# A change to a kernel

A Trainium2 kernel in raw Bass. Each change is traced through the code before it is run; then its result is given, and at the end why.

## The inputs

The reference program's inputs, by name, type and shape:

~~~text
L0_attn_x: float32 [4, 1024, 128]
L0_attn_conv_w: float32 [3, 128]
L0_attn_W_bc: float32 [128, 32]
L0_attn_b_bc: float32 [32]
L0_attn_W_dt: float32 [128, 8]
L0_attn_b_dt: float32 [8]
L0_attn_W_dtp: float32 [8, 128]
L0_attn_b_dtp: float32 [128]
L0_attn_A_log: float32 [128, 16]
L0_attn_Dcoeff: float32 [128]
L0_ffn_w_gate: float32 [352, 128]
L0_ffn_w_up: float32 [352, 128]
L0_ffn_w_down: float32 [128, 352]
~~~

## The kernel

This version passes the check below. Parts that the changes do not touch are left out, as marked.

~~~python
import concourse.bass as bass
from concourse import mybir
from contextlib import ExitStack
fp32 = mybir.dt.float32
bf16 = mybir.dt.bfloat16
u16 = mybir.dt.uint16
ALU = mybir.AluOpType
ACT = mybir.ActivationFunctionType
AX = mybir.AxisListType
BATCH, LENGTH, D = 4, 1024, 128
N = 16
RANK = 8
INNER = 352
UNIT = 512
UNITS = BATCH * LENGTH // UNIT
TILES = UNIT // 128
# ... lines 17 to 21 left out
BLOCK = 16
# ... lines 23 to 43 left out
AT = {
# ... lines 45 to 48 left out
    "act variance": 10, "act y": 11, "act x square": 7, "act h square": 7, "dve db": (15, 3, 7, 11), "pool dtx": 1,
    "dve tiles": (GROUPS, GROUPS, GROUPS + 1, GROUPS + 1),
    "dve x quant": {0: (4, False), 1: (5, True), 2: (5, False), 5: (9, False)},
    "dve h quant": {0: (1, False), 1: (4, False), 2: (5, True), 5: (8, False)}, "pool x norm": 3, "pool xq": 8,
    "pool h norm": 4, "pool h sum": 13, "pool h codes": 15, "pool hq": GROUPS,
# ... lines 54 to 64 left out
POOL_CODES = 2
# ... lines 66 to 73 left out
    def at(self, each, more=0):
        return self.first * each + more
# ... lines 76 to 87 left out
class Order:
# ... lines 89 to 92 left out
    def mark(self, instruction):
        self.n += 1
        return instruction.then_inc(self.semaphore, 1)
# ... lines 96 to 101 left out
def build(nc, x, conv_w, w_bc, b_bc, w_dt, b_dt, w_dtp, b_dtp, a_log, dcoeff, w_gate, w_up, w_down, out):
# ... lines 103 to 106 left out
    with ctx:
# ... lines 108 to 136 left out
        WCOLS = 2 * 3 * D + INNER
# ... lines 138 to 157 left out
        xq = sb("xq", [128, TILES, D])
# ... lines 159 to 164 left out
        class Quant:
            def __init__(self, blocks, rows):
                self.amax, self.scale, self.inv = blocks
                self.norm, self.magic, self.square = rows
# ... lines 169 to 176 left out
        qh = quant_buffers("qh", TILES * INNER)
# ... lines 178 to 198 left out
        ps_b = pb("ps_b", [128, UNIT])
        ps_y = pb("ps_y", [128, UNIT])
        ps_prep = pb("ps_prep", [128, UNIT])
        ps_f1 = pb("ps_f1", [128, 512])
        ps_f2 = pb("ps_f2", [128, 512])
        def tail_quant(i, norm):
            return Quant([tail_amax[:, i, :, 0:TAIL_PAIR], tail_blocks[:, i, 0, :], tail_blocks[:, i, 1, :]],
                         [norm, tail_magic[:, i, 0:INNER // 2].bitcast(bf16), tail_square[:, i, :, 0:TAIL_LINE]])
        def lines(t):
            return t.rearrange("p (a k) -> p a k", k=TAIL_LINE)
        near_gate = (ps_f1, ps_b, ps_decay[2], ps_f1)
        near_up = (ps_f2, ps_decay[0], ps_decay[1], ps_f2)
        last_r, last_r_twin, last_x_norm, last_scale = ps_decay[0], ps_y, ps_b, ps_y[:, 0:TILES * D // BLOCK]
        last_gate = (ps_f1, ps_b, ps_y, ps_decay[0])
        last_up = (ps_f2, ps_decay[2], ps_f2, ps_decay[2])
        last_turn = (ps_decay[1], ps_decay[2], ps_decay[2], ps_decay[1])
        last_order = (0, 1, 3, 2)
        last_down = (ps_f1, ps_f2, ps_y, ps_decay[0])
# ... lines 217 to 228 left out
        def gate_bank(f, i):
            return near_gate[i] if f.first == UNITS - 2 else (ps_f1, ps_f2)[i % 2]
        def up_bank(f, i):
            return near_up[i] if f.first == UNITS - 2 else (ps_f1, ps_f2)[i % 2]
# ... lines 233 to 275 left out
        end_y = sem("end_y")
        rstd_done = [sem(f"rstd_done{n}") for n in range(2)]
# ... lines 278 to 318 left out
        h_sum_done = sem("h_sum_done")
# ... lines 320 to 399 left out
        def _(act):
# ... lines 401 to 418 left out
            def head(a):
                act.wait_ge(prep_mm, 1)
                nc.scalar.activation(x_feat[0][:, 1:UNIT + 1], ps_prep[:], ACT.Copy).then_inc(prep_evac, PREP_EVAC)
# ... lines 422 to 427 left out
                for n in range(STATES):
                    rows = slice(n * E, (n + 1) * E)
# ... lines 430 to 434 left out
                nc.scalar.activation(dtx[:, 0, :], ps_prep[:], ACT.Softplus, bias=bz[:]).then_inc(dt_out, 1)
# ... lines 436 to 451 left out
            def setup_weights(slot):
                if slot == 7:
# ... lines 454 to 456 left out
                    nc.scalar.activation(up_t[:], ps_f2[:, 0:INNER], ACT.Copy, scale=CODE_SCALE).then_inc(wt_taken, 1)
# ... lines 458 to 462 left out
            def x_of(a, o):
# ... lines 464 to 466 left out
                nc.scalar.activation(x_feat[o][:, 1:UNIT + 1], ps_prep[:], ACT.Copy).then_inc(prep_evac, 1)
            def u_of(a, o):
# ... lines 469 to 471 left out
                nc.scalar.activation(u_feat[o][:], ps_prep[:], ACT.Silu).then_inc(u_done, 1)
            def dt_of(a):
# ... lines 474 to 477 left out
                nc.scalar.activation(dtx[:, 0, :], ps_prep[:], ACT.Softplus, bias=bz[:]).then_inc(dt_out, 1)
            def c_of(a, o, m):
# ... lines 480 to 482 left out
                nc.scalar.activation(c_rep[o][:, m, :], ps_prep[:], ACT.Identity,
# ... lines 484 to 503 left out
            def variance(u, n, tile, out=None):
                if u.beyond(1):
                    act.wait_ge(rstd_done[n], u.at(1))
# ... lines 507 to 510 left out
            def rstd_of(u, n):
# ... lines 512 to 515 left out
                nc.scalar.activation(rstd[:], log_var[:], ACT.Exp, scale=-0.5).then_inc(rstd_done[n], 1)
# ... lines 517 to 529 left out
            def x1_of(f):
                act.wait_ge(rstd_done[0], f.at(1, 1))
# ... lines 532 to 537 left out
            def square_x(f, norm):
# ... lines 539 to 541 left out
                nc.scalar.activation(x_square[:, 0:TILES * D // BLOCK, 0:BLOCK], blocked(norm[:]), ACT.Square,
                                     scale=SQUARE_SCALE).then_inc(x_square_done, 1)
            def square_h(g):
                act.wait_ge(h_norm_done, g.at(1, 1))
                nc.scalar.activation(qh.magic[:], qh.norm[:], ACT.Square, scale=SQUARE_SCALE).then_inc(h_square_done, 1)
# ... lines 547 to 559 left out
            def normalised(h, o, tile, n=1, uses=0):
                act.wait_ge(rstd_done[n], h.at(1, 1 + uses))
# ... lines 562 to 567 left out
            def step(b, a, s, f, g, h, p):
                first = not s.beyond(1)
                for k in range(GROUPS):
# ... lines 571 to 587 left out
                    if f is not None and k == AT["act x square"]:
                        square_x(f, qx.norm)
                    if g is not None and k == AT["act h square"]:
                        square_h(g)
                    if h is not None:
                        down(h, 1 - p, k, ps_f2, True)
# ... lines 594 to 603 left out
            def tail(f, g, h, p):
# ... lines 605 to 611 left out
                def square(i):
                    if i in in_bank:
                        act.wait_ge(end_norm, in_bank.index(i) + 1)
                    else:
                        act.wait_ge(last_norm, i)
                    nc.scalar.activation(last_q[i].square, lines(last_q[i].norm), ACT.Square,
                                         scale=SQUARE_SCALE).then_inc(last_square[i], 1)
                def evacuate(i):
                    act.wait_ge(last_turned, last_order.index(i) + 1)
                    nc.scalar.activation(tail_hq_t[:, i, :], last_turn[i][:, 0:3 * 128], ACT.Copy).then_inc(last_evac, 1)
                def y_of_last(i):
                    return last_down[i][:, 0:D]
                def variance_of_last(i):
                    act.wait_ge(last_down_mm, last_order.index(i) + 1)
                    act.wait_ge(rstd_done[0], f.at(1, 1))
                    nc.scalar.activation(squares[0][:, i], y_of_last(i), ACT.Square, scale=D ** -0.5,
                                         accum_out=norm_bufs[0][0][:, i:i + 1]).then_inc(last_var, 1)
                def finish(n):
                    var, log_var, rstd = (t[:, 2 * n:2 * n + 2] for t in norm_bufs[0])
                    act.wait_ge(last_var, 2 * n + 2)
                    nc.scalar.activation(log_var, var, ACT.Ln, bias=eps[:, 0:1]).then_inc(last_ln, 1)
                    act.wait_ge(last_ln, n + 1)
                    nc.scalar.activation(rstd, log_var, ACT.Exp, scale=-0.5).then_inc(last_rstd, 1)
                    act.wait_ge(last_rstd, n + 1)
                    if n == 0:
                        act.wait_ge(stored[p], f.nth(16))
                    for j in range(2 * n, 2 * n + 2):
                        last = nc.scalar.activation(y_out[p][:, j * D:(j + 1) * D], y_of_last(j), ACT.Copy,
                                                    scale=norm_bufs[0][2][:, j:j + 1])
                    last.then_inc(last_y, 1)
                gate(g, NEAR["act tiles"] + 2)
                gate(g, NEAR["act tiles"] + 3)
                act.wait_ge(sum_done, f.at(SETS, SETS))
                nc.scalar.activation(r_feat[:], ps_y[:], ACT.Copy).then_inc(res_done, 1)
                act.wait_ge(last_r_mm, 2)
                variance(f, 0, r_of_last)
                square_x(f, last_x_norm)
                down(h, p, AT["act hq"], ps_prep)
                down(h, p, AT["act hq"] + 1, ps_decay[2])
                down(h, p, AT["act hq"] + 2, ps_prep)
                act.wait_ge(rstd_done[0], f.at(1, 1))
                act.wait_ge(down_mm, f.at(4, 4 - 4 * X1))
                for i in range(TILES):
                    last = nc.scalar.activation(x1[f.first % X1][:, i, :], r_of_last(i), ACT.Copy,
                                                scale=norm_bufs[0][2][:, i:i + 1])
                last.then_inc(x1_done, 1)
                half = TILES * INNER // 2
                act.wait_ge(h_norm_done, g.at(1, 1))
                nc.scalar.activation(qh.magic[:, 0:half], qh.norm[:, 0:half], ACT.Square,
                                     scale=SQUARE_SCALE).then_inc(h_square_done, 1)
                act.wait_ge(last_x_mm, 1)
                nc.scalar.activation(xq_t[:], last_r[:], ACT.Copy).then_inc(xq_evac, 1)
                nc.scalar.activation(qh.magic[:, half:2 * half], qh.norm[:, half:2 * half], ACT.Square,
                                     scale=SQUARE_SCALE).then_inc(h_square_done, 1)
                for i in range(TILES):
                    silu(i)
                square(0)
                tables(EXP_LN)
                square(1)
                down(g, 1 - p, AT["act hq"], ps_b)
                down(g, 1 - p, AT["act hq"] + 1, ps_y)
# ... lines 673 to 686 stand in the diff
                finish(1)
            head(Unit(0))
            run(step, tail)
        @block.gpsimd
        def _(pool):
            nc.gpsimd.memset(ident[:], 0.0).then_inc(masks, 1)
            pool.wait_ge(masks, 1)
            nc.gpsimd.affine_select(out=ident[:], in_=ident[:], compare_op=ALU.not_equal, fill=1.0, base=0,
                                    pattern=[[-1, 128]], channel_multiplier=1).then_inc(masks, 1)
            nc.gpsimd.memset(power[:], -0.5).then_inc(masks, 1)
            nc.gpsimd.memset(eps[:], EPS).then_inc(masks, 1)
            pool.wait_ge(masks, 4)
            order_x, order_h = Order(pool, x_code_order, POOL_CODES), Order(pool, h_code_order, POOL_CODES)
            def times_c(s, j, p):
                pool.wait_ge(scan_done, s.at(GROUPS, 2 * j + 2))
                if j % SET_PAIRS == 0 and not s.beyond(1):
                    pool.wait_ge(head_c_done, j // SET_PAIRS + 1)
                elif j == 0:
                    pool.wait_ge(prep_evac, s.at(PREP_EVAC, PREP_EVAC))
                if j % SET_PAIRS == 0 and (s.beyond(1) or j >= PRODUCTS):
                    pool.wait_ge(sum_done, s.at(SETS, (j - PRODUCTS) // SET_PAIRS + 1))
                nc.gpsimd.tensor_tensor(in_turn(product[:, j % PRODUCTS]), in_turn(groups(s, 2 * j, 2)),
                                        in_turn(over(c_rep[p][:, j // SET_PAIRS, :], 2)),
                                        ALU.mult).then_inc(product_done, 1)
            def dtx_of(a, o):
                pool.wait_ge(dt_out, a.at(1, 1))
                for c in range(QUADS):
                    pool.wait_ge(dt_in[c], a.at(16 * STATES))
                nc.gpsimd.tensor_tensor(dtx[:, 1, :], dtx[:, 0, :], x_feat[o][:, 1:UNIT + 1], ALU.mult).then_inc(dtx_done, 1)
            def norm_of(f):
                var, var_eps, rstd = norm_bufs[0]
                pool.wait_ge(var_done[0], f.at(1, 1))
                nc.gpsimd.tensor_tensor(var_eps[:], var[:], eps[:], ALU.add).then_inc(norm_order, 1)
                pool.wait_ge(norm_order, 1)
                nc.gpsimd.tensor_tensor(rstd[:], var_eps[:], power[:], ALU.pow).then_inc(rstd_done[0], 1)
            def code_sum(order, u, b, width, magic_done):
                order.unit(u)
                pool.wait_ge(magic_done, u.at(1, 1))
                order.mark(nc.gpsimd.tensor_tensor(b.norm[:, 0:width], b.norm[:, 0:width], b.magic[:, 0:width], ALU.add))
            def code_sub(order, b, width):
                order.need()
                order.mark(nc.gpsimd.tensor_tensor(b.magic[:, 0:width], b.norm[:, 0:width], b.magic[:, 0:width],
                                                   ALU.subtract))
            def gate(f, slot):
                if slot == AT["pool x norm"]:
                    pool.wait_ge(x_inv_done, f.at(1, 1))
                    nc.gpsimd.tensor_tensor(blocked(qx.norm[:]), blocked(flat(x1[f.first % X1][:])),
                                            spread_out(qx.inv[:, 0:TILES * D // BLOCK]), ALU.mult).then_inc(x_norm_done, 1)
                if slot == AT["pool xq"]:
                    code_sum(order_x, f, qx, TILES * D, x_magic_done)
                    code_sub(order_x, qx, TILES * D)
                    order_x.need()
                    if f.beyond(1):
                        pool.wait_ge(gate_mm, f.at(2 + TILES, 2 - 2 - TILES))
                    nc.gpsimd.tensor_tensor(blocked(flat(xq[:])), blocked(qx.magic[:, 0:TILES * D]),
                                            spread_out(qx.scale[:, 0:TILES * D // BLOCK]), ALU.mult).then_inc(xq_done, 1)
            def quant(g, slot):
                if slot == AT["pool h norm"]:
                    pool.wait_ge(h_inv_done, g.at(1, 1))
                    nc.gpsimd.tensor_tensor(blocked(qh.norm[:]), blocked(flat(hidden[:])),
                                            spread_out(qh.inv[:]), ALU.mult).then_inc(h_norm_done, 1)
                if slot == AT["pool h sum"]:
                    code_sum(order_h, g, qh, TILES * INNER, h_magic_done)
                if slot == AT["pool h codes"]:
                    code_sub(order_h, qh, TILES * INNER)
                if slot == AT["pool hq"]:
                    order_h.need()
                    if g.beyond(1):
                        pool.wait_ge(down_mm, g.at(4, -1))
                    nc.gpsimd.tensor_tensor(blocked(flat(hq[:])), blocked(qh.magic[:]),
                                            spread_out(qh.scale[:]), ALU.mult).then_inc(hq_done, 1)
            def step(b, a, s, f, g, h, p):
                for k in range(GROUPS):
                    if a is not None and k == prep_places(a)["pool dtx"]:
                        dtx_of(a, 1 - p)
                    if s is not None and k % 2 and (a is not None or k < GROUPS - QUADS):
                        times_c(s, k // 2, p)
                    if g is not None:
                        quant(g, k)
                    if a is None and k == GROUPS - 1 and AT["pool hq"] >= GROUPS:
                        quant(g, AT["pool hq"])
                    if h is not None:
                        quant(h, k + GROUPS)
                    if f is not None:
                        gate(f, k)
            def tail(f, g, h, p):
                def normalise(i):
                    pool.wait_ge(last_inv, i)
                    nc.gpsimd.tensor_tensor(blocked(last_q[i].norm), blocked(hidden[:, i, :]),
                                            spread_out(last_q[i].inv), ALU.mult).then_inc(last_norm, 1)
                def code(i):
                    q = last_q[i]
                    order_last.unit(Unit(i - 1))
                    pool.wait_ge(last_magic, i)
                    order_last.mark(nc.gpsimd.tensor_tensor(q.norm, q.norm, q.magic, ALU.add))
                    order_last.need()
                    order_last.mark(nc.gpsimd.tensor_tensor(q.magic, q.norm, q.magic, ALU.subtract))
                    order_last.need()
                    nc.gpsimd.tensor_tensor(blocked(tail_hq[:, i]), blocked(q.magic), spread_out(q.scale),
                                            ALU.mult).then_inc(last_hq, 1)
                order_last = Order(pool, last_code_order, POOL_CODES)
# ... lines 788 to 798 stand in the diff
                code(1)
                code(2)
                pool.wait_ge(end_y, 4)
                pool.wait_ge(y_done, h.at(1, 1))
                nc.gpsimd.tensor_tensor(norm_bufs[1][2][:], norm_bufs[1][0][:], power[:],
                                        ALU.pow).then_inc(rstd_done[1], 1)
            def head():
                norm, magic = qh.norm[:, 0:WCOLS], qh.magic[:, 0:WCOLS]
                pool.wait_ge(w_magic_done, 1)
                nc.gpsimd.tensor_tensor(norm, norm, magic, ALU.add).then_inc(w_code_order, 1)
                pool.wait_ge(w_code_order, 1)
                nc.gpsimd.tensor_tensor(norm, norm, magic, ALU.subtract).then_inc(w_code_order, 1)
                pool.wait_ge(w_code_order, 2)
                nc.gpsimd.tensor_tensor(blocked(wquant), blocked(norm), spread_out(qh.scale[:, 0:WCOLS // BLOCK]),
                                        ALU.mult).then_inc(wq_ready, 1)
            head()
            run(step, tail)
        @block.vector
        def _(dve):
            setup = Order(dve, setup_order, 0)
            codes = Order(dve, code_order, 0)
            codes.unit(Unit(0))
            order_g = Order(dve, gate_order, DVE_GATE)
            order_q = Order(dve, quant_order, DVE_QUANT)
            setup.unit(Unit(0))
            setup.mark(nc.vector.memset(x_feat[0][:, 0:1], 0.0))
            setup.mark(nc.vector.memset(x_feat[1][:, UNIT + 1:UNIT + 2], 0.0))
            setup.mark(nc.vector.memset(wraw[96:128, 2 * D:3 * D], 0.0))
            setup.mark(nc.vector.memset(wraw[96:128, 5 * D:6 * D], 0.0))
            setup.mark(nc.vector.memset(qx.amax[:], 1.0))
            setup.mark(nc.vector.memset(x_square[:, TILES * D // BLOCK, :], 0.0))
            dve.wait_ge(masks, 2)
            dve.wait_ge(taps_in, 16)
            nc.vector.tensor_scalar(half_taps[:], taps[:], 0.5, None, ALU.mult).then_inc(conv_order, 1)
            nc.vector.tensor_scalar(center[:], ident[:], 1.0 / D, None, ALU.subtract)
            nc.vector.tensor_reduce(out=gather[:], in_=ident[:].rearrange("p (n e) -> p e n", n=STATES),
                                    axis=AX.X, op=ALU.add)
            dve.wait_ge(conv_order, 1)
            dve.wait_ge(prep_evac, PREP_EVAC)
            nc.vector.tensor_scalar(conv_0, x_feat[0][:, 1:UNIT + 1], half_taps[:, 1:2], None,
                                    ALU.mult).then_inc(conv_order, 1)
            dve.wait_ge(conv_order, 2)
            nc.vector.scalar_tensor_tensor(out=conv_0, in0=x_feat[0][:, 0:UNIT], scalar=half_taps[:, 0:1], in1=conv_0,
                                           op0=ALU.mult, op1=ALU.add).then_inc(conv_order, 1)
            dve.wait_ge(conv_order, 3)
            dve.wait_ge(halo_in[0], 16)
            nc.vector.scalar_tensor_tensor(out=conv_0, in0=x_feat[0][:, 2:UNIT + 2], scalar=half_taps[:, 2:3], in1=conv_0,
                                           op0=ALU.mult, op1=ALU.add).then_inc(conv_done, 1)
            dve.wait_ge(z_weights, 1)
            nc.vector.tensor_copy(wz[:], ps_f1[:, 0:D]).then_inc(z_ready, 1)
            nc.vector.tensor_tensor(bz[:], ps_f1[:, D:D + 1], bdtp[:], ALU.add).then_inc(z_ready, 1)
            dve.wait_ge(conv_done, 1)
            dve.wait_ge(tanh_done, 1)
            nc.vector.scalar_tensor_tensor(out=u_feat[0][:], in0=tanh_c[:], scalar=1.0, in1=conv_0,
                                           op0=ALU.add, op1=ALU.mult).then_inc(u_done, 1)
            dve.wait_ge(vec_in, 16 * 3)
            for n in range(STATES):
                rows = slice(n * E, (n + 1) * E)
                setup.mark(nc.vector.tensor_copy(bbc_rep[rows].rearrange("p k m -> p (k m)"),
# ... lines 858 to 862 left out
            setup.mark(nc.vector.tensor_scalar(dskip1[:], dskip[:], 1.0, None, ALU.add))
# ... lines 864 to 869 left out
            def quant_op(n, src, dst, b, width, twice=1.0):
                blocks = width // BLOCK
                wide = b is qx or b is qh and width == TILES * INNER
                amax = b.amax[:].rearrange("p a r -> p (a r)") if b is qh else b.amax
                magic, norm = b.magic[:, 0:width], b.norm[:, 0:width]
                if n == 0 and wide:
                    return rows_of_amax(b, src, slice(0, blocks // ROW))
                if n == 0 and b.square is not None:
# ... lines 878 to 885 left out
                if n == 1 and b.square is not None:
# ... lines 887 to 893 left out
                if n == 3:
                    return nc.vector.tensor_tensor(blocked(norm), blocked(src), spread_out(b.inv[:, 0:blocks]),
                                                   ALU.mult)
                if n == 4:
                    high = norm.bitcast(u16).rearrange("p (w two) -> p w two", two=2)[:, :, 1]
                    return nc.vector.tensor_scalar(magic.bitcast(u16), high, EXPONENT, None, ALU.bitwise_and)
                if n == 5:
                    return nc.vector.tensor_scalar(magic, magic, 1.0, MAGIC, ALU.max, ALU.mult)
                if n == 9:
                    square, to = (x_square[:, :, 0:BLOCK], blocked(b.magic[:, 0:width + BLOCK])) if b is qx \
                        else (b.magic[:], b.magic[:]) if b.square is None else (b.square, lines(b.magic))
                    return nc.vector.tensor_scalar(to, square, MAGIC_LOW, MAGIC_HIGH, ALU.add, ALU.min)
                if n == 6:
                    return nc.vector.tensor_tensor(norm, norm, magic, ALU.add)
                if n == 7:
                    return nc.vector.tensor_tensor(norm, norm, magic, ALU.subtract)
                return nc.vector.tensor_tensor(blocked(dst), blocked(norm), spread_out(b.scale[:, 0:blocks]),
                                               ALU.mult)
            def head():
# ... lines 913 to 918 left out
                for n in range(6):
                    setup.need()
                    last = quant_op(n, wraw, wquant, qh, WCOLS)
                    if n < 5:
                        setup.mark(last)
                    else:
                        last.then_inc(w_magic_done, 1)
            def half_times_b(part):
                cs = slice(2 * part, 2 * part + 2)
# ... lines 928 to 930 left out
                nc.vector.scalar_tensor_tensor(
                    out=db[0][:, cs], in0=over(ps_b[:], 2), scalar=bbc_rep[:, 0, 0:1], in1=dt_rep[0][:, cs, 1, :],
                    op0=ALU.add, op1=ALU.mult).then_inc(db_done if part else db_half, 1)
            def times_b(s, m, p):
# ... lines 935 to 940 left out
                nc.vector.scalar_tensor_tensor(
                    out=db[m % DB][:], in0=over(ps_b[:], QUADS), scalar=bbc_rep[:, 0, m:m + 1], in1=dt_rep[p][:, :, 1, :],
# ... lines 943 to 962 left out
            def gate(f, slot, early):
                src = flat(x1[f.first % X1][:])
                for n in [n for n, place in AT["dve x quant"].items() if place == (slot, early)]:
# ... lines 966 to 982 left out
                    else:
                        order_g.mark(last)
# ... lines 985 to 989 left out
            def quant(g, slot, early):
                for n in [n for n, place in AT["dve h quant"].items() if place == (slot, early)]:
# ... lines 992 to 1000 left out
                    last = quant_op(9 if n == 5 else n, flat(hidden[:]), None, qh, TILES * INNER, HIDDEN_SCALE)
# ... lines 1002 to 1006 left out
                    else:
                        order_q.mark(last)
            def times_last_c(s, k):
# ... lines 1010 to 1013 left out
                nc.vector.scalar_tensor_tensor(
                    out=product[:, j % PRODUCTS, k % 2, :], in0=ps_prep[:], scalar=bbc_rep[:, 1, SETS - 1:SETS],
# ... lines 1016 to 1039 left out
            def tail(f, g, h, p):
                src, most = flat(hidden[:]), (TILES - 1) * INNER // BLOCK // ROW
                def first_amax_of_hidden():
                    order_q.unit(g)
                    dve.wait_ge(hidden_done, g.at(TILES, TILES - 1))
                    rows_of_amax(qh, src, slice(0, most))
                def last_amax_of_hidden():
                    gate(g, NEAR["dve tiles"][TILES - 1], False)
                    dve.wait_ge(hidden_done, g.at(TILES, TILES))
                    order_q.mark(rows_of_amax(qh, src, slice(most, TILES * INNER // BLOCK // ROW)))
                def scale_of_hidden():
                    dve.wait_ge(hq_done, g.at(1))
                    order_q.need()
                    order_q.mark(quant_op(1, None, None, qh, TILES * INNER, HIDDEN_SCALE))
                    order_q.need()
                    quant_op(2, None, None, qh, TILES * INNER, HIDDEN_SCALE).then_inc(h_inv_done, 1)
                def sum_of_hidden(cols, n):
                    dve.wait_ge(h_square_done, g.at(1, n))
                    nc.vector.tensor_scalar(qh.magic[:, cols], qh.magic[:, cols], MAGIC_LOW, MAGIC_HIGH,
                                            ALU.add, ALU.min).then_inc(h_magic_done, 1)
                    dve.wait_ge(h_magic_done, g.at(1, n))
                    nc.vector.tensor_tensor(qh.norm[:, cols], qh.norm[:, cols], qh.magic[:, cols],
                                            ALU.add).then_inc(h_sum_done, 1)
                x_inv = qx.inv[:, 0:TILES * D // BLOCK]
                def norm_of_x():
# ... lines 1065 to 1067 left out
                    order_g.mark(quant_op(0, last_r_twin[:], None, qx, TILES * D))
                    order_g.need()
                    order_g.mark(quant_op(1, None, None, qx, TILES * D))
# ... lines 1071 to 1077 left out
                    codes.mark(nc.vector.tensor_scalar(
                        last_scale.rearrange("p (a r) -> p a r", r=ROW), qx.amax[:, 0:lines_of_x, 0:ROW],
                        1.0 / (6.0 * TIE_DOWN), 1e-12, ALU.mult, ALU.max))
                def codes_of_x():
                    x_scale = x_inv
                    dve.wait_ge(x_square_done, f.at(1, 1))
                    quant_op(9, None, None, qx, TILES * D).then_inc(x_magic_done, 1)
                    dve.wait_ge(rstd_done[0], f.at(1, 1))
                    codes.need()
                    codes.mark(nc.vector.tensor_tensor(
                        x_scale.rearrange("p (q b) -> p q b", q=TILES),
                        last_scale.rearrange("p (q b) -> p q b", q=TILES),
                        norm_bufs[0][2][:].rearrange("p (q a) -> p q a", a=1).broadcast_to([128, TILES, D // BLOCK]),
                        ALU.mult))
                    dve.wait_ge(x_magic_done, f.at(1, 1))
                    codes.mark(nc.vector.tensor_tensor(last_x_norm[:], last_x_norm[:], qx.magic[:, 0:TILES * D], ALU.add))
                    codes.need()
                    codes.mark(nc.vector.tensor_tensor(last_x_norm[:], last_x_norm[:], qx.magic[:, 0:TILES * D],
                                                       ALU.subtract))
                    codes.need()
                    dve.wait_ge(gate_mm, f.at(2 + TILES, 2 - 2 - TILES))
                    nc.vector.tensor_tensor(blocked(flat(xq[:])), blocked(last_x_norm[:]), spread_out(x_scale),
                                            ALU.mult).then_inc(xq_done, 1)
                def held(i):
                    return last_q[i].norm if i in in_bank else hidden[:, i, :]
                def hidden_of_last(i):
                    dve.wait_ge(last_silu, i + 1)
                    dve.wait_ge(last_up_mm, i + 1)
                    nc.vector.tensor_tensor(held(i), hidden[:, i, :], last_up[i][:, 0:INNER],
                                            ALU.mult).then_inc(last_hidden, 1)
                    dve.wait_ge(last_hidden, i + 1)
                    codes.mark(quant_op(0, held(i), None, last_q[i], INNER, HIDDEN_SCALE))
                    codes.need()
                    codes.mark(quant_op(1, None, None, last_q[i], INNER, HIDDEN_SCALE))
                    codes.need()
                    last = quant_op(2, None, None, last_q[i], INNER, HIDDEN_SCALE)
                    if i in in_bank:
                        codes.mark(last)
                    else:
                        last.then_inc(last_inv, 1)
                def norm_of_last(i):
                    codes.need()
                    quant_op(3, held(i), None, last_q[i], INNER).then_inc(end_norm, 1)
                def magic_of_last(i):
                    dve.wait_ge(last_square[i], 1)
                    quant_op(9, None, None, last_q[i], INNER, HIDDEN_SCALE).then_inc(last_magic, 1)
                def codes_of_last(i):
                    dve.wait_ge(last_square[i], 1)
                    dve.wait_ge(end_norm, in_bank.index(i) + 1)
                    codes.mark(quant_op(9, None, None, last_q[i], INNER, HIDDEN_SCALE))
                    for n in (6, 7):
                        codes.need()
                        codes.mark(quant_op(n, None, None, last_q[i], INNER, HIDDEN_SCALE))
                    codes.need()
                    quant_op(8, None, tail_hq[:, i], last_q[i], INNER).then_inc(end_hq, 1)
                def y_of_near():
                    var, _, rstd = norm_bufs[1]
                    bank, o = ps_b[:], 1 - p
# ... lines 1136 to 1144 stand in the diff
                    dve.wait_ge(end_y, 4)
                    dve.wait_ge(rstd_done[1], g.at(1, 1))
                    dve.wait_ge(stored[o], g.nth(16))
                    dve.wait_ge(y_done, h.at(1, 1))
                    nc.vector.tensor_tensor(
                        y_out[o][:].rearrange("p (q d) -> p q d", q=TILES), qx.norm[:].rearrange("p (q d) -> p q d", q=TILES),
                        rstd[:].rearrange("p (q a) -> p q a", a=1).broadcast_to([128, TILES, D]),
                        ALU.mult).then_inc(y_done, 1)
                times_last_c(f, GROUPS - 1)
                for i in range(TILES - 1):
                    gate(g, NEAR["dve tiles"][i], False)
                first_amax_of_hidden()
                last_amax_of_hidden()
                norm_of_x()
                scale_of_hidden()
                codes_of_x()
                for i in range(2):
                    sum_of_hidden(slice(i * TILES * INNER // 2, (i + 1) * TILES * INNER // 2), i + 1)
                hidden_of_last(0)
                norm_of_last(0)
                hidden_of_last(1)
                codes_of_last(0)
                hidden_of_last(2)
                magic_of_last(1)
                hidden_of_last(3)
                norm_of_last(3)
                magic_of_last(2)
                codes_of_last(3)
                y_of_near()
            head()
            half_times_b(0)
            run(step, tail)
        @block.tensor
        def _(pe):
            pe.wait_ge(masks, 2)
            def head(a):
                pe.wait_ge(x_in[0], 16)
                for i in range(TILES):
                    last = nc.tensor.transpose(ps_prep[:, i * 128:(i + 1) * 128], x_tok[0][:, i, :], ident[:])
                last.then_inc(prep_mm, 1)
                pe.wait_ge(z_in, 16 * 4)
                nc.tensor.matmul(ps_f1[:, 0:D], wdt_t, wdtp, start=True, stop=True)
                nc.tensor.matmul(ps_f1[:, D:D + 1], wdtp, bdt[:], start=True, stop=True).then_inc(z_weights, 1)
                pe.wait_ge(prep_evac, PREP_EVAC)
                pe.wait_ge(z_ready, 2)
                pe.wait_ge(u_done, 1)
                nc.tensor.matmul(ps_prep[:], wz[:], u_feat[0][:], start=True, stop=True).then_inc(prep_mm, PREP_MM - 1)
                pe.wait_ge(selectors, 1)
                spread_b(a, 0, 0)
                for m in range(3):
                    c_of_first(m)
            def c_of_first(m):
                if m:
                    pe.wait_ge(head_c_done, m)
                nc.tensor.matmul(ps_y[:], wbc_rep[:, 1, m], u_feat[0][:], start=True, stop=True).then_inc(head_c, 1)
            def setup_weights(slot):
                if slot == 6:
                    pe.wait_ge(wq_ready, 1)
                    pe.wait_ge(z_ready, 2)
                    for i, bank in enumerate((ps_f1, ps_f2)):
# ... lines 1205 to 1231 left out
            def prep(a, o, slot):
                at = prep_places(a)
                if slot == at["pe x"]:
# ... lines 1235 to 1238 left out
                    for i in range(TILES):
                        last = nc.tensor.transpose(ps_prep[:, i * 128:(i + 1) * 128], x_tok[o][:, i, :], ident[:])
                    last.then_inc(prep_mm, 1)
                if slot in at["pe conv"]:
# ... lines 1243 to 1247 left out
                    for tap in ((0, 1, 2)[i:] if len(at["pe conv"]) == i + 1 else (i,)):
                        last = nc.tensor.matmul(ps_prep[:], tap_diag[:, tap], x_feat[o][:, tap:tap + UNIT],
# ... lines 1250 to 1252 left out
                if slot == at["pe z"]:
                    pe.wait_ge(u_done, a.at(1, 1))
                    nc.tensor.matmul(ps_prep[:], wz[:], u_feat[o][:], start=True, stop=True).then_inc(prep_mm, 1)
            def c_of(a, o, m):
# ... lines 1257 to 1260 left out
                nc.tensor.matmul(ps_prep[:], wbc_rep[:, 1, m], u_feat[o][:], start=True, stop=True).then_inc(prep_mm, 1)
            def spread_b(u, m, o):
                if u.beyond(1) or m:
                    pe.wait_ge(db_done, u.at(SETS, m))
                nc.tensor.matmul(ps_b[:], wbc_rep[:, 0, m], u_feat[o][:], start=True, stop=True).then_inc(b_mm, 1)
            def gate(f, slot):
# ... lines 1267 to 1276 left out
                if f.first == UNITS - 2 and places(f)["pe xq"] - 4 <= slot < places(f)["pe xq"]:
                    pe.wait_ge(x1_done, f.at(1, 1))
                    unread(ps_f1, 2)
# ... lines 1280 to 1294 left out
            def gate_of(f, i):
# ... lines 1296 to 1303 left out
                nc.tensor.matmul((ps_f1, ps_f2)[i % 2][:, 0:INNER], xq_t[:, i * 128:(i + 1) * 128], gate_t[:],
                                 start=True, stop=True).then_inc(gate_mm, 1)
            def up_of(f, i):
                pe.wait_ge(*((silu_done, f.at(TILES, 3 + i)) if i < 2 else (hidden_done, f.at(TILES, i - 1))))
                nc.tensor.matmul((ps_f1, ps_f2)[i % 2][:, 0:INNER], xq_t[:, i * 128:(i + 1) * 128], up_t[:],
                                 start=True, stop=True).then_inc(up_mm, 1)
            def unread(bank, n):
                for _ in range(n):
                    nc.tensor.matmul(bank[:, 0:INNER], ident[:], gate_t[:], start=True, stop=True)
# ... lines 1313 to 1334 left out
            def down(h, slot, bank, bank_free=None, turned=0):
# ... lines 1336 to 1347 left out
                if slot in AT["pe down"]:
                    n = AT["pe down"].index(slot)
                    each = TILES // len(AT["pe down"])
                    for i in range(n * each, (n + 1) * each):
                        down_tile(h, i, bank)
            def down_tile(h, i, bank):
                if i == 0:
                    pe.wait_ge(hq_evac, h.at(3, 3))
                last = project(bank, slice(i * D, (i + 1) * D), x1[h.first % X1][:, i, :],
                               lambda j, rows: hq_t[0:rows, j, i * 128:(i + 1) * 128])
                if i == TILES - 1:
                    last.then_inc(down_mm, 1)
            def step(b, a, s, f, g, h, p):
                first = not s.beyond(1)
                for k in range(GROUPS):
# ... lines 1363 to 1383 left out
                    if h is not None:
                        down(h, k, ps_f2, (hidden_done, g.at(TILES, TILES)) if k == AT["pe hq"] else None)
# ... lines 1386 to 1395 left out
            def tail(f, g, h, p):
# ... lines 1397 to 1399 left out
                        pe.wait_ge(last_product, c + 1)
                        last = nc.tensor.matmul(ps_y[c * E:(c + 1) * E, :], gather[:],
                                                product[:, (m * SET_PAIRS + c // 2) % PRODUCTS, c % 2, :],
                                                start=False, stop=True)
                    last.then_inc(sum_done, 1)
                def r_of_last():
                    pe.wait_ge(res_done, f.at(1, 1))
                    pe.wait_ge(hidden_done, g.at(TILES, 2))
                    for bank in (last_r_twin, last_r):
                        for i in range(TILES):
                            last = nc.tensor.matmul(bank[:, i * D:(i + 1) * D], r_feat[:, i * 128:(i + 1) * 128],
                                                    center[:], start=True, stop=True)
                        last.then_inc(last_r_mm, 1)
                def x_of_last():
                    pe.wait_ge(x1_done, f.at(1, 1))
                    pe.wait_ge(xq_done, f.at(1, 1))
                    for i in range(TILES):
                        last = nc.tensor.transpose(last_r[:, i * 128:(i + 1) * 128], xq[:, i, :], ident[:])
                    last.then_inc(last_x_mm, 1)
                def gate_of_last(i):
                    gate_free = ((silu_done, f.at(TILES)), (xq_done, f.at(1, 1)), (xq_done, f.at(1, 1)),
                                 (xq_evac, f.at(1, 1)))[i]
                    if i == 0:
                        pe.wait_ge(xq_evac, f.at(1, 1))
                    pe.wait_ge(*gate_free)
                    nc.tensor.matmul(last_gate[i][:, 0:INNER], xq_t[:, i * 128:(i + 1) * 128], gate_t[:],
                                     start=True, stop=True).then_inc(last_gate_mm, 1)
                def up_of_last(i):
                    up_free = ((hidden_done, f.at(TILES)), (silu_done, f.at(TILES)), (last_hidden, 1), (last_hidden, 2))[i]
                    pe.wait_ge(*up_free)
                    nc.tensor.matmul(last_up[i][:, 0:INNER], xq_t[:, i * 128:(i + 1) * 128], up_t[:],
                                     start=True, stop=True).then_inc(last_up_mm, 1)
                def turn(i):
                    if i in in_bank:
                        pe.wait_ge(end_hq, in_bank.index(i) + 1)
                    else:
                        pe.wait_ge(last_hq, i)
                    pe.wait_ge(*{0: (hidden_done, f.at(TILES)), 1: (last_hidden, TILES),
                                 3: (last_evac, 1), 2: (last_evac, 2)}[i])
                    for j, (start, rows) in enumerate(CHUNKS):
                        last = nc.tensor.transpose(last_turn[i][0:rows, j * 128:(j + 1) * 128],
                                                   tail_hq[:, i, start:start + rows], ident[:])
                    last.then_inc(last_turned, 1)
                def project_tile(i):
                    pe.wait_ge(last_evac, last_order.index(i) + 1)
                    if i == 1:
                        pe.wait_ge(last_hidden, 3)
                    project(last_down[i], slice(0, D), x1[f.first % X1][:, i, :],
                            lambda j, rows: tail_hq_t[0:rows, i, j * 128:(j + 1) * 128]).then_inc(last_down_mm, 1)
                near_up_of(g, 2)
                sum_of_last()
                near_up_of(g, 3)
                r_of_last()
                down(h, AT["pe hq"], ps_prep, (last_product, QUADS))
                down(h, AT["pe hq"] + 1, ps_decay[2], (silu_done, f.at(TILES, -1)), 1)
                pe.wait_ge(silu_done, f.at(TILES))
# ... lines 1456 to 1470 stand in the diff
                down(g, AT["pe hq"], ps_b, (last_silu, 2))
                down(g, AT["pe hq"] + 1, ps_y, (last_silu, 3), 1)
# ... lines 1473 to 1482 stand in the diff
                project_tile(3)
                project_tile(2)
            head(Unit(0))
            run(step, tail)
_INS = ['L0_attn_x', 'L0_attn_conv_w', 'L0_attn_W_bc', 'L0_attn_b_bc', 'L0_attn_W_dt', 'L0_attn_b_dt',
        'L0_attn_W_dtp', 'L0_attn_b_dtp', 'L0_attn_A_log', 'L0_attn_Dcoeff', 'L0_ffn_w_gate', 'L0_ffn_w_up',
        'L0_ffn_w_down']
def kernel(**inputs):
    import numpy as _np
    import concourse.bacc as _bacc
    from concourse.bass_utils import run_bass_kernel_spmd as _run
    nc = _bacc.Bacc("TRN2", target_bir_lowering=False, num_devices=1)
    arrays, args = {}, []
    for name in _INS:
        a = _np.ascontiguousarray(inputs[name])
        arrays[f"in_{name}"] = a
        args.append(nc.dram_tensor(f"in_{name}", a.shape, mybir.dt.from_np(a.dtype), kind="ExternalInput").ap())
    args.append(nc.dram_tensor("out_0", (BATCH, LENGTH, D), fp32, kind="ExternalOutput").ap())
    build(nc, *args)
    r = _run(nc, [arrays], core_ids=[0])
    return r.results[0]["out_0"]
~~~

## The check

Each version is built for the chip and then run in the instruction-level simulator with its race detector on. The run must end, and the outputs must be finite and agree with the reference within bounds. A version can fail by a data race, a semaphore race, a deadlock, NaN or inf, wrong values, a read of memory that it has not written, or a refusal by the build. The simulator fills memory that was never written with NaN and refuses most reads of bytes that still belong to an earlier tile.

## Change 1, to the kernel above

~~~diff
--- before.py
+++ after.py
@@ -673,14 +673,14 @@
                 evacuate(0)
                 square(2)
                 down(g, 1 - p, AT["act hq"] + 2, ps_b)
+                square(3)
                 down(h, p, AT["act variance"], ps_prep, True, xq)
-                square(3)
+                evacuate(1)
+                variance_of_last(0)
                 down(h, p, AT["act y"], ps_prep)
-                variance_of_last(0)
-                evacuate(1)
-                variance_of_last(1)
                 evacuate(3)
                 evacuate(2)
+                variance_of_last(1)
                 finish(0)
                 variance_of_last(3)
                 variance_of_last(2)
@@ -788,11 +788,8 @@
                 norm_of(f)
                 quant(g, AT["pool h norm"])
                 order_h.unit(g)
-                for i in range(2):
-                    cols = slice(i * TILES * INNER // 2, (i + 1) * TILES * INNER // 2)
-                    pool.wait_ge(h_sum_done, i + 1)
-                    last = nc.gpsimd.tensor_tensor(qh.magic[:, cols], qh.norm[:, cols], qh.magic[:, cols], ALU.subtract)
-                order_h.mark(last)
+                pool.wait_ge(h_sum_done, 2)
+                order_h.mark(nc.gpsimd.tensor_tensor(qh.magic[:], qh.norm[:], qh.magic[:], ALU.subtract))
                 quant(g, AT["pool hq"])
                 normalise(1)
                 normalise(2)
@@ -1136,9 +1133,9 @@
                     dve.wait_ge(down_mm, g.at(4, 4))
                     nc.vector.tensor_copy(qx.norm[:], bank).then_inc(end_y, 1)
                     dve.wait_ge(end_y, 1)
+                    dve.wait_ge(rstd_done[1], g.at(1))
                     nc.vector.tensor_tensor(flat(xq[:]), qx.norm[:], qx.norm[:], ALU.mult).then_inc(end_y, 1)
                     dve.wait_ge(end_y, 2)
-                    dve.wait_ge(rstd_done[1], g.at(1))
                     nc.vector.tensor_reduce(out=var[:], in_=xq[:], axis=AX.X, op=ALU.add).then_inc(end_y, 1)
                     dve.wait_ge(end_y, 3)
                     nc.vector.tensor_scalar(var[:], var[:], 1.0 / D, EPS, ALU.mult, ALU.add).then_inc(end_y, 1)
@@ -1456,15 +1453,16 @@
                 pe.wait_ge(hidden_done, f.at(TILES))
                 unread(ps_f1, 2)
                 down(h, AT["pe hq"] + 2, ps_prep, None, 1)
+                unread(ps_f2, 1)
                 down_tile(h, 0, ps_prep)
                 x_of_last()
+                down_tile(h, 1, ps_prep)
                 for i in range(2):
                     gate_of_last(i)
                     up_of_last(i)
                 gate_of_last(2)
                 gate_of_last(3)
                 up_of_last(2)
-                down_tile(h, 1, ps_prep)
                 up_of_last(3)
                 down_tile(h, 2, ps_prep)
                 down_tile(h, 3, ps_prep)
@@ -1473,10 +1471,11 @@
                 turn(0)
                 down(g, AT["pe hq"] + 2, ps_b, None, 1)
                 project_tile(0)
-                for i in range(3):
+                for i in range(2):
                     down_tile(g, i, ps_b)
                 turn(1)
-                down_tile(g, 3, ps_b)
+                for i in range(2, TILES):
+                    down_tile(g, i, ps_b)
                 turn(3)
                 project_tile(1)
                 turn(2)
~~~

### Trace

1. The hunks in order.
 - ACT tail: `square(3)` goes ahead of the variance of h, `evacuate(1)` and `variance_of_last(0)` go ahead of `down(h, p, AT["act y"], ps_prep)`, and `variance_of_last(1)` goes after `evacuate(2)`. Semaphores include `end_norm`, `last_turned`, `last_evac`, `last_var`.
 - Pool: two half subtracts on `qh.magic` become one, behind `h_sum_done` 2.
 - DVE `y_of_near`: the `rstd_done[1]` wait moves before the write of `xq`.
 - PE: `unread(ps_f2, 1)` is added, and `down_tile(h, 1, ps_prep)` moves ahead of the last gates.
 - PE: `turn(1)` now precedes `down_tile(g, 2)` as well as tile 3.

2. Units: f.first=7, g=6, h=5 by the pipeline (`f.first == UNITS - 2` names the near unit). Does the early `square(3)` wait in a cycle? It waits on `end_norm` 2, from `norm_of_last(3)`. DVE first needs `last_square[0]`, `last_square[1]`, all silus, and `up_of_last(3)`. Those squares and silus precede it on ACT, and `up_of_last(3)` waits only on `last_hidden` 2. The tile-3 norm location is in a left-out line, but ACT still reads it before the same three remaining evacuations. No cycle.

3. Can `evacuate(1)` before y of h block? It waits on `last_turned` 2. PE reaches `turn(1)` after `project_tile(0)` (`last_evac` 1, already on ACT) and `down_tile(g, 0)` and `down_tile(g, 1)`, whose `hq_evac` comes from ACT's earlier `down(g, ...)`. `turn(1)` waits on `last_hidden` 4 and `last_hq` 1. Pool's `code(1)` needs `last_magic` 1, from DVE `magic_of_last(1)`, which precedes `hidden_of_last(3)`. Pool's preceding `normalise(2)` needs `last_inv` 2, from `hidden_of_last(2)`. None needs y of h.

4. Remaining ACT sequence: `evacuate(3)` needs `turn(3)`, which waits on `end_hq` 2 and `last_evac` 1. `codes_of_last(3)` precedes `y_of_near` on DVE, so the new wait there cannot hold it. `project_tile(1)` needs `last_evac` 2 and `last_hidden` 3. `turn(2)` needs `last_hq` 2 and `last_evac` 2. `evacuate(2)` then meets `last_turned` 4. The ACT order 0, 1, 3, 2 agrees with `last_order`.

5. Does a late `variance_of_last(1)` lose its bank? It reads `ps_f2`; after `project_tile(1)`, tiles 3 and 2 go to `ps_decay[0]` and `ps_y`. Tile 0 stays in `ps_f1`. `finish(0)` waits on `last_var` 2, and the first two increments are still tiles 0 and 1; tiles 3 and 2 bring 4 for `finish(1)`. Counts hold.

6. Pool: does one subtract read anything early? `sum_of_hidden` increments `h_sum_done` once per half, each after its magic and sum. Wait 2 covers both halves. `order_h.mark` still runs once, so `quant(g, AT["pool hq"])` needs the same count. The operands are the full SBUF buffers already used by `blocked(qh.magic[:])`. DVE needs no half subtract to issue the other sum.

7. DVE `xq`: ACT's variance of h is given `xq` as scratch. `rstd_done[1]` at `g.at(1)` is 6, which is h's `at(1, 1)`, and rstd follows that variance. The wait now precedes the square into `xq`, so both write and reduce are ordered. Is there a cycle? ACT's variance of h is before `evacuate(1)` and needs PE's h tiles, finished before `turn(0)`. Pool's final `pow` waits on `end_y` 4 only after `code(2)`. The hq copies and turns therefore do not depend on the wait.

8. `unread(ps_f2, 1)`: who still reads `ps_f2`? The bank holds `near_up[3]`, read by DVE tile 3 of g. The line above, `pe.wait_ge(hidden_done, f.at(TILES))`, is 28, which is 6*4+4, so that read has completed. The next use is `up_of_last(0)` with `start=True`, later on PE; matmuls complete in program order. The output is 352 fp32, 1408 bytes, inside one 2 KiB bank. `ident` and `gate_t` are the operands of the existing `unread`.

9. `down_tile(h, 1, ps_prep)` early: tile 0 waits on `hq_evac` h.at(3,3), so the transposes in `ps_prep` have been evacuated and `hq_t` is complete. Tile 1 takes columns 128 to 255, with tile 0's accumulation already finished, so a later start clears no open group. `down_mm` rises only at tile 3, so its sequence is unchanged and ACT cannot read `ps_prep` early.

10. g tiles 2 and 3 after `turn(1)`: they write `ps_b`, and the turn writes `ps_decay[2]`. The `ps_b` transposes were evacuated before g tile 0. `down_mm` for g.at(4,4)=28 comes after tile 3, and `y_of_near` waits for it. `evacuate(1)` may overlap tile 2's reads of `hq_t`; it writes `tail_hq_t`, whose allocation is left out. Tile 3 already stood there, and the printed names show no overlap. `turn(1)` has no reliance on g tile 2.

11. Forecast weighing: no wait cycle, altered count or unordered bank access is found. The riskiest new access is the `ps_f2` dummy write, closed by `pe.wait_ge(hidden_done, f.at(TILES))`; the earlier evacuation of tile 1 is closed by the chain in step 3. What remains is hidden aliasing of tail buffers. The version is expected to pass.

Verdict before the run: it passes the check (chance of passing: 87 in 100).

### Result

The version passed the check. It also gave the right result on a Trainium2 chip.

## Why change 1 passed

A near version failed with a data race:

~~~text
RaceCondition: Single-core race (core 0)
WRITE(xq) without proper synchronization with prior op WRITE(xq) which is Activation instruction #423, but this WRITE is only synchronized with Activation instructions through #422.
Prior Instruction I-1157 : ACT Activation wait:S[rstd_done1]>=5 out=[dt.float32@xq_set:[[512, 128], [1, 128]], dt.float32@var1_set:[[4, 128], [1, 1]]] in=[dt.float32@ps_prep_set:[[512, 128], [1, 128]], 0, 0.08838834764831845, 0] func=ActivationFunctionType.Square 
[cut]
~~~

From that version to this one:

~~~diff
--- before.py
+++ after.py
@@ -1134,7 +1134,7 @@
                     nc.vector.tensor_copy(qx.norm[:], bank).then_inc(end_y, 1)
                     dve.wait_ge(end_y, 1)
+                    dve.wait_ge(rstd_done[1], g.at(1))
                     nc.vector.tensor_tensor(flat(xq[:]), qx.norm[:], qx.norm[:], ALU.mult).then_inc(end_y, 1)
                     dve.wait_ge(end_y, 2)
-                    dve.wait_ge(rstd_done[1], g.at(1))
                     nc.vector.tensor_reduce(out=var[:], in_=xq[:], axis=AX.X, op=ALU.add).then_inc(end_y, 1)
                     dve.wait_ge(end_y, 3)
@@ -1454,8 +1454,8 @@
                 unread(ps_f1, 2)
                 down(h, AT["pe hq"] + 2, ps_prep, None, 1)
-                unread(ps_f2, 2)
+                unread(ps_f2, 1)
                 down_tile(h, 0, ps_prep)
                 x_of_last()
-                unread(ps_f2, 2)
+                down_tile(h, 1, ps_prep)
                 for i in range(2):
                     gate_of_last(i)
@@ -1464,5 +1464,4 @@
                 gate_of_last(3)
                 up_of_last(2)
-                down_tile(h, 1, ps_prep)
                 up_of_last(3)
                 down_tile(h, 2, ps_prep)
~~~

The weakest place is the shared scratch `xq`. ACT's variance of h writes it through `down(h, p, AT["act variance"], ps_prep, True, xq)`, and `y_of_near` on DVE then overwrites it with `flat(xq[:])`.

Before the change, `square(3)` followed that variance on ACT. `codes_of_last(3)` waits on `last_square[3]` ahead of `y_of_near`, so DVE had also waited past the variance. Change 1 puts `square(3)` first, and that cover is lost. `down_mm` at 28 does not replace it: PE's g tiles need ACT only up to copies that precede the variance.

What holds now is `dve.wait_ge(rstd_done[1], g.at(1))`, value 6, placed before the square. The sixth increment comes from h's own rstd, which needs the variance. `rstd_of` shows the increment, but its call for h is left out.

The near version has the same ACT order but waits after the square, guarding only the reduce. Its message names I-1157, ACT #423, which waits `rstd_done1` at 5 (h.at(1)) and writes `xq`. DVE was ordered only through #422, likely `square(3)`. The printed part of the message does not show the DVE instruction; it is likely the `tensor_tensor` into `xq`.

The rule is that a second engine's write must wait for the first writer's completion; the message reports its breach as a write "without proper synchronization".

The trace in hindsight. The forecast was right. Step 7 decided it: value 6 follows h's variance and now precedes both write and reduce. It did not see that moving `square(3)` had removed the old cover, although step 2 examined that move.

Step 11 is false in "The riskiest new access is the `ps_f2` dummy write": that bank was already free at `hidden_done` 28, while the `xq` overwrite is the one whose misplaced wait gave a race.

Recounted and sound: 7*4=28 for `hidden_done`, 6*4+4=28 for `down_mm`, 352*4=1408 bytes.

Step 9 is false in "`down_mm` rises only at tile 3": `g.at(4, 4)` counts four increments a unit and `down_tile` gives one, so the other three lie in left-out lines. Its conclusion stands, because the moved tile 1 increments nothing.

Steps 2 and 10 leaned on left-out buffers, and step 7 on the left-out call of `rstd_of`. The pass settles the simulator's view of hidden aliasing; the separate chip run gave the right result.

To carry over. When an instruction that increments a semaphore is moved ahead of another on the same engine, list which later waits on it also covered the instruction it passed, and check that every shared scratch write has another wait placed before the overwrite, not merely before the next read.
